# A change to a kernel

A Trainium2 kernel in Tile. Each change is traced through the code before it is run; then its result is given, and at the end why.

## The kernel

This version passes the check below. Parts that the changes do not touch are left out, as marked.

~~~python
from contextlib import ExitStack
import numpy as np
import concourse.bass as bass
import concourse.tile as tile
from concourse import bass_isa, mybir
from concourse._compat import with_exitstack
from concourse.masks import make_identity
FP = mybir.dt.float32
BF = mybir.dt.bfloat16
I32 = mybir.dt.int32
U8 = mybir.dt.uint8
HF = mybir.dt.float16
AF = mybir.ActivationFunctionType
ALU = mybir.AluOpType
AX = mybir.AxisListType
PSUM = bass.MemoryType.PSUM
DRAM = bass.MemoryType.DRAM
P = 128
D = 128
DE = 64
H = 8
EPS = 1e-5
SLOPE = 0.2
NB = 7
GT = 8
CG = 4
BLKS = 6
MORE = 2
# ... lines 29 to 38 stand in the diff
HOLD = 7
LATE = 3
R = 4
WR = 260
CH = 104
class Plan:
    def __init__(self, n, e, nb, groups):
        self.n, self.e, self.nb, self.groups = n, e, nb, groups
        at = lambda c: groups * c // 403
        ends = [at(part[-1]) for part in PARTS]
        self.parts = list(zip([0] + ends[:-1], ends))
        def means(g0, g1):
            return [
                (min(e, g1 * GT * P) - g0 * GT * P) * max(0, -(-(n - b) // nb)) / n
                for b in range(nb)
            ]
        self.tiles = [
# ... lines 56 to 62 stand in the diff
        self.fill = [
            [min(most, -(-int(most * P - m + 4.5 * m**0.5) // P)) for m in means(*part)]
            for part in self.parts[:TABS]
        ]
        self.lo = [[(most - f) * P for f in fill] for fill in self.fill]
        self.gate = max(
            g for g in range(self.parts[0][1])
            if all(m + 4.5 * m**0.5 <= lo for m, lo in zip(means(0, g), self.lo[0]))
        )
        self.rounds = []
        for p, (g0, g1) in enumerate(self.parts):
            t0 = 0
            for g in map(at, PARTS[p][:-1]):
                t = int(min(m - 4.4 * m**0.5 for m in means(g0, g)) // P) - t0
                assert t > 0
                self.rounds.append((p, g, t0, t))
# ... lines 79 to 87 stand in the diff
            else:
# ... lines 89 to 94 stand in the diff
):
    nc = tc.nc
    nb = x.shape[1]
    rows = P * nb
    T = src.shape[1]
    G = T // GT
    HALF = GT * P // 2
    const = ctx.enter_context(tc.tile_pool(name="gconst", bufs=1))
    dram = ctx.enter_context(tc.tile_pool(name="gdram", bufs=1, space=DRAM))
    tq = dram.tile([rows, D], FP, name="tq")
    tk = dram.tile([rows, D], FP, name="tk")
    tv = dram.tile([rows, D], FP, name="tv")
    acc = [dram.tile([rows + P, D], FP, name=f"acc{r}") for r in range(R)]
    srcI = const.tile([P, T], I32)
    nc.sync.dma_start(out=srcI, in_=src)
    nc.vector.tensor_scalar(srcI, srcI, rows - 1, None, op0=ALU.min)
    dstI = const.tile([P, T], I32)
    nc.sync.dma_start(out=dstI, in_=dst)
    ident = const.tile([P, P], FP)
    make_identity(nc, ident)
    below = const.tile([P, P], FP)
    nc.gpsimd.memset(below, 1.0)
    nc.gpsimd.affine_select(
        out=below, in_=below, compare_op=ALU.is_gt, fill=0.0, base=0,
        pattern=[[-1, P]], channel_multiplier=1,
    )
    spare = const.tile([P, 1], FP)
    nc.gpsimd.iota(spare, pattern=[[0, 1]], base=rows, channel_multiplier=1,
                   allow_small_or_imprecise_dtypes=True)
    eps = const.tile([P, 1], FP)
    nc.vector.memset(eps, EPS)
    def row_bcast(ap, n, name):
        t = const.tile([P, n], FP, name=name)
        nc.scalar.dma_start(out=t, in_=ap.to_broadcast([P, n]))
        return t
    b2_b = row_bcast(b2.rearrange("h o -> o h"), H, "b2_b")
    gamma_b = row_bcast(gamma, D, "gamma_b")
    beta_b = row_bcast(beta, D, "beta_b")
# ... lines 133 to 135 left out
    with tc.tile_pool(name="gprep", bufs=1) as prep, tc.tile_pool(
        name="gnodes", bufs=3
    ) as nodes, tc.tile_pool(name="gpprep", bufs=1, space=PSUM) as pprep, tc.tile_pool(
        name="gpnode", bufs=4, space=PSUM
    ) as pnode:
        zero = prep.tile([P, (nb + 1) * D], FP)
        nc.gpsimd.memset(zero, 0.0)
        for r in range(R):
            if r == 0:
                nc.scalar.dma_start(out=acc[0][rows:, :], in_=zero[:, :D])
# ... lines 146 to 149 left out
        W, WeS, bias = first_layer(nc, prep, pprep, WqT, WkT, WeT, Wv, Wn, A1, bq, bk, be, bv, bn, b1)
        nc.vector.memset(We2, 0.0)
        nc.vector.tensor_copy(We2[0:DE, 0, :], WeS[0:DE, :])
        nc.vector.tensor_copy(We2[DE:P, 1, :], WeS[DE:P, :])
        Wf = W.rearrange("k s d -> k (s d)")
        for g in range(nb // NB):
# ... lines 156 to 166 left out
            for s, t in enumerate((tq, tk, tv, acc[0][:rows, :])):
# ... lines 168 to 175 left out
    def gather(to, table, idx, t):
        nc.gpsimd.indirect_dma_start(
            out=to, out_offset=None, in_=table[:, :],
            in_offset=bass.IndirectOffsetOnAxis(ap=idx[:, t : t + 1], axis=0),
        )
    S = const.tile([P, T], FP)
    with tc.tile_pool(name="gea", bufs=3) as eap, tc.tile_pool(
# ... lines 183 to 185 left out
    ) as php, tc.tile_pool(name="gpsc", bufs=2, space=PSUM) as pscp:
        for c0 in range(0, G, CG):
            ng = min(CG, G - c0)
            nt = ng * GT
            eat = eap.tile([P, CG, HALF], FP)
            nc.sync.dma_start(out=eat[:, :ng, :], in_=ea[:, c0 : c0 + ng, :])
            psc = pscp.tile([P, CG * GT, H], FP)
            for gi in range(ng):
# ... lines 194 to 199 left out
                for h in range(2):
                    ph = php.tile([D, HALF], FP)
                    nc.tensor.matmul(ph, We2[:, h, :], eat[:, gi, :], start=True, stop=False)
# ... lines 203 to 229 left out
    t0 = n_edges // P
# ... lines 231 to 242 left out
    nc.scalar.activation(S, S, AF.Exp, bias=nmx, scale=1.0 / H, accum_out=sm)
# ... lines 244 to 247 left out
    nc.vector.tensor_scalar(S, S, rs, None, op0=ALU.mult)
# ... lines 249 to 254 left out
    ) as pTp, tc.tile_pool(name="gpo", bufs=4, space=PSUM) as pop:
        def front(g):
# ... lines 257 to 261 left out
            for q in range(GT // 4):
# ... lines 263 to 268 left out
                for i in range(4):
# ... lines 270 to 281 left out
                    sels.append(sel)
            cols = slice(g * GT, (g + 1) * GT)
# ... lines 284 to 290 left out
        def back(g, vg, sels, idx):
# ... lines 292 to 299 left out
            for i in range(GT):
                nc.gpsimd.indirect_dma_start(
                    out=acc[i % R][:, :],
                    out_offset=bass.IndirectOffsetOnAxis(ap=idx[:, i : i + 1], axis=0),
                    in_=so[:, i, :], in_offset=None, compute_op=ALU.add,
# ... lines 305 to 312 left out
    with tc.tile_pool(name="gfin", bufs=2) as fp, tc.tile_pool(name="gst", bufs=4) as stp:
        for g in range(nb // NB):
            bl = slice(g * NB, (g + 1) * NB)
            xs = fp.tile([P, NB, D], FP)
            nc.scalar.dma_start(out=xs, in_=x[:, bl, :])
            parts = fp.tile([P, R, NB, D], FP)
            for r in range(R):
                nc.sync.dma_start(
                    out=parts[:, r, :, :],
                    in_=acc[r][:rows, :].rearrange("(p b) d -> p b d", p=P)[:, bl, :],
                )
            y = fp.tile([P, NB, D], FP)
            nc.vector.tensor_add(y, parts[:, 0, :, :], parts[:, 1, :, :])
            y2 = fp.tile([P, NB, D], FP)
            nc.gpsimd.tensor_add(y2, parts[:, 2, :, :], parts[:, 3, :, :])
            nc.vector.tensor_add(y, y, y2)
            two_norms(nc, fp, stp, y, xs, gamma_b, beta_b, eps, out[:, bl, :])
def first_layer(nc, prep, pprep, WqT, WkT, WeT, Wv, Wn, A1, bq, bk, be, bv, bn, b1):
# ... lines 331 to 335 left out
    weT2 = prep.tile([D, 2, DE], FP)
# ... lines 337 to 341 left out
    W = prep.tile([D, 4, D], FP)
# ... lines 343 to 358 left out
    WeS = prep.tile([P, D], FP)
    nc.vector.tensor_copy(WeS, pe)
# ... lines 361 to 367 left out
    return W, WeS, bias
# ... lines 369 to 407 left out
def sorted_path(
    ctx, tc, plan, flag, x, xT, src, dst, dst_g, bounds, xN, ea, WqT, WkT, WeT, Wv, Wn, A1, A2,
    bq, bk, be, bv, bn, b1, b2, gamma, beta, out,
):
    nc = tc.nc
    nb = plan.nb
    T = src.shape[1]
    G = T // GT
    NBK = nb + 1
    EG = GT * P
    const = ctx.enter_context(tc.tile_pool(name="const", bufs=1))
    dram = ctx.enter_context(tc.tile_pool(name="dram", bufs=1, space=DRAM))
# ... lines 420 to 424 left out
    rtab = [dram.tile([plan.rows, WR], FP, name=f"rtab{k}") for k in range(TABS)]
# ... lines 426 to 443 left out
    for j, part in enumerate((1.0, -1.0)):
        nc.vector.tensor_scalar(
            A2s[:, H + 1 + j : H + 2 + j], A2s[:, H : H + 1], part * SLOPE / (1 - SLOPE), None,
# ... lines 447 to 453 left out
    for j, part in enumerate((1.0, -1.0)):
        nc.vector.tensor_scalar(
            b2_r[:, H + 1 + j : H + 2 + j], b2_r[:, H : H + 1], part * SLOPE / (1 - SLOPE), None,
# ... lines 457 to 463 left out
    nc.vector.memset(headsum, 0.0)
    signs = const.tile([32, 1], FP)
    nc.gpsimd.memset(signs, 1 - SLOPE)
    nc.gpsimd.affine_select(
        out=signs, in_=signs, compare_op=ALU.not_equal, fill=SLOPE - 1, base=-(H + 2),
        pattern=[[0, 1]], channel_multiplier=1,
    )
    for j in range(4):
        nc.scalar.dma_start(out=b2_c[32 * j : 32 * j + 32, :], in_=b2_d)
        nc.vector.tensor_copy(headsum[32 * j : 32 * j + 32, j : j + 1], signs)
    fmax = max(plan.tiles[k] - plan.cap // P + max(plan.fill[k]) for k in range(TABS))
    zeros = dram.tile([P, fmax, WR], FP, name="zeros")
    empty = None
    def empties(pool):
        nonlocal empty
        empty = pool.tile([P, fmax, WR], FP, name="empty")
        nc.vector.memset(empty, 0.0)
        nc.sync.dma_start(out=zeros, in_=empty)
    def fill(k, n):
        b, top = 0, plan.tiles[k]
        while b < nb:
            m = 1
            while m < n and b + m < nb and plan.fill[k][b + m] == plan.fill[k][b]:
                m += 1
            a = plan.cap // P - plan.fill[k][b]
            if a < top:
                yield b, m, a, top - a
            b += m
    def fill_piece(k, b, m, a, f, source=None):
        cap = plan.cap
        piece = nc.sync.dma_start(
            out=rtab[k][b * cap : (b + m) * cap, :]
            .rearrange("(b c) w -> b c w", b=m)[:, a * P : (a + f) * P, :]
            .rearrange("b (p k) w -> p b (k w)", p=P),
            in_=(empty if source is None else source)[:, :f, :]
            .rearrange("p (o k) w -> p o (k w)", o=1)
            .to_broadcast([P, m, f * WR]),
        ).ins
# ... lines 502 to 508 stand in the diff
    hp = pool("hid", 5)
    Wqh, bias_qh, Wkv, bias_kv = (
        wts[:, 2 * D * i : 2 * D * (i + 1)].rearrange("k (s d) -> k s d", s=2)
        for wts in [hp.tile([D, 4 * P], FP, name="hm") for _ in range(2)] for i in range(2)
    )
    ng = nb // NB
    def kv_product(xt, pool, j):
        pn = pool.tile([P, 4 * P], FP, name="ph")
        nc.tensor.matmul(
            pn[:, : 2 * D], xt[:, j, :], Wkv.rearrange("k s d -> k (s d)"), start=True, stop=True
        )
        return pn
    def kv_biased(ns, j, pn):
        nc.vector.tensor_add(
            ns[:, j, :, :], pn[:, : 2 * D].rearrange("p (s d) -> p s d", s=2), bias_kv
        )
    def kv_rows(c):
        return kvtab[c * NB * P : (c + 1) * NB * P, :].rearrange("(p b) w -> p (b w)", p=P)
    with tc.tile_pool(name="prep", bufs=1) as prep, tc.tile_pool(
        name="pprep", bufs=1, space=PSUM
    ) as pprep, tc.tile_pool(name="pnode", bufs=4, space=PSUM) as pnode:
        W, We_, bias = first_layer(
            nc, prep, pprep, WqT, WkT, WeT, Wv, Wn, A1, bq, bk, be, bv, bn, b1
        )
        nc.vector.tensor_copy(Wkv, W[:, 1:3, :])
        nc.vector.tensor_copy(bias_kv, bias[:, 1:3, :])
        xt = prep.tile([D, NB, P], FP, name="xt")
        nc.sync.dma_start(out=xt, in_=xN[:, 0, :, :])
        ns = prep.tile([P, NB, 2, D], FP, name="ns")
        for j in range(NB):
            kv_biased(ns, j, kv_product(xt, pnode, j))
        skv = prep.tile([P, NB, 3, 2, D], BF, name="skv")
        rest = ns
        for s in range(3):
            nc.vector.tensor_copy(skv[:, :, s, :, :], rest)
            if s < 2:
                less = prep.tile([P, NB, 2, D], FP, name=f"less{s}")
# ... lines 546 to 555 stand in the diff
    bad = const.tile([P, 4 + 2 * NR], FP)
    nc.vector.memset(bad, -1.0)
    blk = const.tile([P, T], BF)
    srcl = const.tile([P, T], U8)
    twin = const.tile([P, T], U8)
    start = const.tile([1, G], I32)
    chunks = [(0, min(CH, G))] + [
        (g, min(g + CH // 2, G)) for g in range(CH, G, CH // 2)
    ]
    mm = const.tile([P, 2, len(chunks)], FP)
    nc.vector.memset(mm, 0.0)
    def edges(tmp, c, size):
        g0, g1 = chunks[c]
        m = g1 - g0
        dI = tmp.tile([size, EG], I32, name="dI")
        nc.sync.dma_start(out=dI[:m, :], in_=dst_g[g0:g1, :])
        ts = slice(g0 * GT, g1 * GT)
        sI = tmp.tile([P, size * GT], I32, name="sI")
        nc.sync.dma_start(out=sI[:, : m * GT], in_=src[:, ts])
        yield
        first = tmp.tile([size, 1], FP, name="first")
        nc.vector.tensor_scalar(
            first[:m, :], dI[:m, 0:1], float(nb * P - SPAN - 1), 0.0,
            op0=ALU.min, op1=ALU.max,
        )
        db = tmp.tile([size, EG], U8, name="db")
        nc.vector.tensor_scalar(db[:m, :], dI[:m, :], first[:m, :], None, op0=ALU.subtract)
        nc.sync.dma_start(out=dtab[g0:g1, :], in_=db[:m, :])
        dl = tmp.tile([size, EG], BF, name="dl")
        nc.vector.tensor_scalar(dl[:m, :], dI[:m, :], first[:m, :], None, op0=ALU.subtract)
        row = tmp.tile([size, 1], I32, name="row")
        nc.vector.tensor_scalar(row[:m, :], first[:m, :], 3.0, None, op0=ALU.mult)
        nc.sync.dma_start(out=stab[g0:g1, :], in_=row[:m, :])
        yield
        nc.vector.tensor_reduce(mm[:m, 0, c : c + 1], dl[:m, :], AX.X, ALU.max)
        yield
        nc.vector.tensor_reduce(mm[:m, 1, c : c + 1], dl[:m, :], AX.X, ALU.min)
        nc.sync.dma_start(out=start[:, g0:g1], in_=stab[g0:g1, :].rearrange("g o -> o g"))
# ... lines 594 to 624 left out
    with tc.tile_pool(name="tmp", bufs=1) as tmp:
        for _ in edges(tmp, 0, CH):
            pass
    def spans():
        lim = const.tile([P, 2], FP)
        for i, (op, most) in enumerate(((ALU.max, SPAN - 1.0), (ALU.min, 0.0))):
            nc.vector.tensor_reduce(lim[:, i : i + 1], mm[:, i, :], AX.X, op)
            sign = 1.0 if op == ALU.max else -1.0
            nc.vector.tensor_scalar(
                bad[:, i : i + 1], lim[:, i : i + 1], sign, -sign * most, op0=ALU.mult, op1=ALU.add
            )
    node = const.tile([P, 1], FP)
    nc.vector.tensor_scalar(node, iotaP, 1.0 / 3, -1.0 / 3, op0=ALU.mult, op1=ALU.add)
    nc.vector.tensor_scalar(node, node, 1.5 * 2.0**23, None, op0=ALU.add)
    nc.vector.tensor_scalar(node, node, 1.5 * 2.0**23, None, op0=ALU.subtract)
    spare = const.tile([P, 1], FP)
    nc.vector.tensor_scalar(
        spare, node, SPAN - 0.5, -512.0, op0=ALU.is_gt, op1=ALU.mult
    )
    nc.vector.tensor_add(node, node, spare)
    above = const.tile([P, P], BF)
    nc.gpsimd.memset(above, 1.0)
    nc.gpsimd.affine_select(
        out=above, in_=above, compare_op=ALU.is_gt, fill=0.0, base=0,
        pattern=[[1, P]], channel_multiplier=-1,
    )
    rest = const.tile([P, P], BF)
    nc.vector.tensor_scalar(rest, above, -1.0, 1.0, op0=ALU.mult, op1=ALU.add)
    making = ctx.enter_context(ExitStack())
    def far(name, bufs, **k):
        return making.enter_context(tc.tile_pool(name=name, bufs=bufs, side="right", **k))
    one = far("one", 1)
    eap = far("ea", 3)
    dsp = far("dst", 2)
    wp = far("win", 2)
    kvp = far("kvs", 5)
    lp = far("plc", 2)
    ixp = far("idx", 6)
    rp = far("rec", 6)
    pkvp = far("pkv", 1, space=PSUM)
    pcp = far("pcn", 1, space=PSUM)
    late = {}
    qp = pool("qs", 3)
    slp = pool("sl", 7)
    rowp = pool("row", 2)
    op_ = pool("oht", 3)
# ... lines 671 to 677 stand in the diff
    pscp = pool("psc", 1, space=PSUM)
    psmp = pool("psm", 2, space=PSUM)
    pair = [None]
    data, ids, ohds, ohs, few, ats, idxs = {}, {}, {}, {}, {}, {}, {}
    firsts = []
# ... lines 683 to 688 stand in the diff
        nc.gpsimd.iota(placed[t], pattern=[[1, t]], base=-t * P, channel_multiplier=t,
                       allow_small_or_imprecise_dtypes=True)
    def begin(p):
        pcs[p] = pcp.tile([P, 4 * P], FP, name="pc")[:, :NBK]
        nc.tensor.matmul(
            pcs[p], ident[0:NP, p : p + 1].to_broadcast([NP, P]), firsts[0], start=True,
            stop=False, skip_group_check=True,
        )
    def make(p):
        g0, g1 = plan.parts[p]
        mine = [r for r, q in enumerate(plan.rounds) if q[0] == p]
        gates = {plan.rounds[r][1]: r for r in mine}
        def load(g):
            if g >= G:
                return
            if g % 2 == 0:
                m = min(2, G - g)
                eat = eap.tile([P, 2, EG // 2], FP)
                nc.sync.dma_start(out=eat[:, :m, :], in_=ea[:, g : g + m, :])
                pair[0] = eat
            eat = pair[0][:, g % 2, :]
            ready[g] = made_rows[0]
            row = nc.values_load(
                start[0:1, g : g + 1], engines=[mybir.EngineType.SP],
                skip_runtime_bounds_check_because="starts are held within the table on the chip",
            )
            kvs = kvp.tile([P, 2 * D], BF)
            nc.sync.dma_start(
                out=kvs,
                in_=kvtab.rearrange("n (s w) -> (n s) w", s=3)[bass.ds(row, P), :],
            )
            data[g] = eat, kvs
        def load_ids(g):
            if g >= G or g % 2:
                return
            m = min(2, G - g)
            dstb = dsp.tile([P, 2, EG], U8)
            nc.sync.dma_start(
# ... lines 727 to 733 left out
        def onehots(g):
# ... lines 735 to 746 left out
            with nc.allow_low_precision("counts of up to eight"):
# ... lines 748 to 750 left out
            row, first = ids.pop(g)
            wide = wp.tile([P, 3, 3 * P + 2], BF, name="ohd")
            for r in (slice(0, 3),) if g + 1 < G or first else (slice(0, 2), slice(2, 3)):
                to = wide[:, r, : 3 * P]
                cols = slice(3 * P * r.start, min(3 * P * r.stop, row.shape[1]))
# ... lines 756 to 758 left out
            ohds[g] = [
                wide[:, t // 3, t % 3 * P : t % 3 * P + P] for t in range(first, first + GT)
# ... lines 761 to 764 left out
                pcs[p + (g >= g1)], m, few[g], start=False, stop=False, skip_group_check=True
            )
        def before(g):
            if g >= G:
                return
            if g == g1:
                ended(gates[g])
                begin(p + 1)
            elif g in gates:
                certain(gates[g])
            if p == 0 and g == plan.gate:
                gated()
            count(g, above)
        def masked(g):
            if g >= G:
                return
            ats[g] = one.tile([P, GT, NBK], FP, name="ats")
            nc.vector.tensor_tensor(
                ats[g].rearrange("p (h t) b -> p h t b", h=2),
                pcs[p + (g >= g1)].rearrange("p (o q b) -> p o q b", o=1, q=1)
                .to_broadcast([P, 2, 4, NBK]),
                ohs.pop(g).rearrange("p h b t -> p h t b"), op=ALU.mult,
            )
        def places(g):
            if g >= G:
                return
            pos = lp.tile([P, GT], FP)
            nc.vector.tensor_reduce(pos, ats.pop(g), AX.X, ALU.add)
            idx = ixp.tile([P, GT], I32)
            nc.vector.scalar_tensor_tensor(
                idx, pos, float(plan.rows - GT), twin[:, g * GT : (g + 1) * GT],
                op0=ALU.min, op1=ALU.add,
            )
            idxs[g] = idx
        def after(g):
            if g < G:
                count(g, rest)
                few.pop(g)
# ... lines 803 to 820 stand in the diff
            nc.scalar.activation(rec[:, :, :, : 2 * D], pk, AF.Copy)
# ... lines 822 to 828 stand in the diff
            for h in range(2):
                for i in range(2):
# ... lines 831 to 839 stand in the diff
                        tc.declare_no_dep(
                            one_tile, group=f"rows{p}.{k}", reason="rows of their own"
                        )
                    for k in range(at):
# ... lines 844 to 850 stand in the diff
            if p == 0 and g == plan.gate:
                names = {"low": NP + 2 * mine[-1]}
            elif g in gates:
                row = NP + 2 * gates[g]
                names = {"low": row, "high": row + 1} if g == g1 else {"low": row}
            else:
                return
            lims[p] = [one.tile([P, NBK], FP, name=name) for name in names]
            for lim, row in zip(lims[p], names.values()):
                nc.sync.dma_start(out=lim, in_=bounds[row : row + 1, :].to_broadcast([P, NBK]))
        def worst(a, b, to, c):
            nc.vector.tensor_tensor(to, a, b, op=ALU.subtract)
            nc.vector.tensor_reduce(bad[:, c : c + 1], to, AX.X, ALU.max)
        def gated():
            low = lims.pop(p)[0]
            worst(pcs[p], low, low, 3 + 2 * NR)
        def certain(r):
            low = lims.pop(p)[0]
            worst(low, pcs[p], low, 2 + 2 * r)
        def ended(r):
            run = pcs.pop(p)
            low, over = lims.pop(p)
            worst(low, run, low, 2 + 2 * r)
            worst(run, over, over, 3 + 2 * r)
            t = plan.rounds[r][3]
            masks[r] = maskp.tile([P, nb * max(placed)], BF, name="mask")
            nc.vector.tensor_tensor(
                masks[r][:, : nb * t].rearrange("p (b t) -> p b t", t=t),
                placed[t].rearrange("p (o t) -> p o t", o=1).to_broadcast([P, nb, t]),
                over[:, :nb].rearrange("p (b o) -> p b o", o=1).to_broadcast([P, nb, t]),
                op=ALU.is_ge,
            )
        if p == 0:
            firsts.append(const.tile([NP, NBK], FP, name="firsts"))
            nc.sync.dma_start(out=firsts[0], in_=bounds[:NP, :])
            for g in range(4):
                load_ids(g)
                load(g)
# ... lines 889 to 893 left out
        for g in range(g0, g1):
# ... lines 895 to 898 left out
            pk = rows(g, 0)
# ... lines 900 to 902 left out
            evacuate(g, 0, pk)
# ... lines 904 to 906 left out
            pk = rows(g, 2)
            masked(g + 1)
            yield
            evacuate(g, 2, pk)
# ... lines 911 to 915 left out
        if p == NP - 1:
            ended(gates[g1])
    units = []
    for p, (*_, t) in enumerate(plan.rounds):
        wide = max(1, min(BLK, WIDTH // t))
        units += [
            (p, list(range(b, min(b + wide, nb))), t) for b in range(0, nb, wide)
        ]
    NU = len(units)
# ... lines 925 to 932 left out
    def spare_buffer(i):
        j = i - (NU - sum(p == NR - 1 for p, _, _ in units))
        return int(j >= 0 and j % (BLKS + MORE) % (BLKS // MORE + 1) == BLKS // MORE)
    def lags(p, nk):
# ... lines 937 to 941 left out
        return dict(
            every=max(8, L), lead=turn + 8, sources=-turn - 2 - e, turn=-turn,
            turned=-turn + 1 + e, spread=-turn + 3 + 2 * e, q=-9, onehot=-1 - e, sloped=1,
            leaky=2, scores=L + 1, above=L + 2 + e, heads=L + 3 + 2 * e, maxima=f, maximum=f + 1,
# ... lines 946 to 949 left out
    def last_lags(nk):
        L, e = 2 * nk, int(nk > 3)
        turn, f = 12 + e, L + 6 + e
        return dict(
            every=max(6, L), lead=22 + 3 * e, sources=-turn - 3, turn=-turn, turned=-turn + 2,
            spread=-turn + 5, q=-9, onehot=-2, sloped=1, leaky=2, scores=L + 1, above=L + 3,
            heads=L + 5, maxima=f, maximum=f + 1, reference=f + 2 + e, weights=f + 3 + e,
            old=f - 1, lowered=f + 6 + e, select=f + 1 + e, weigh=f + 3 + e, add=f + 5 + e,
            total=f + 4 + e + L, store=f + 7 + e + L,
        )
    def sums_of(bp):
        plans, s0, first, free, done, starts, ends = [], 19, None, ([], []), [], {}, {}
        for p, bs, t in units:
            nt = len(bs) * t
            nk = -(-nt // 4)
            o = lags(p, nk)
            if plans:
                s0 += plans[-1][4]["every"]
            mine = free[spare_buffer(len(plans))]
            held = MORE if mine is free[1] else BLKS
            load_at = mine[-held] + 1 if len(mine) >= held else 0
            lead = o["lead"] if p in starts or p == 0 else o["lead"] + LATE
            s0 = max(s0, load_at + lead - 1)
            if first is not None:
                s0 = max(s0, first - o["maxima"])
            if len(done) > 1:
                s0 = max(s0, done[-2] + 1 - o["heads"])
            load_at = max(load_at, s0 - lead)
            mine.append(s0 + o["total"] - 1)
            done.append(s0 + o["total"])
            first = s0 + o["maxima"] + 2 * nk
            starts.setdefault(p, load_at)
            ends[p] = load_at
            plans.append((nt, nk, s0, load_at, o))
        steps = {}
        def do(step, fn, *args, late=0):
            steps.setdefault(max(int(step // 1), 0), []).append((late + step % 1, fn, args))
        def load(i):
# ... lines 988 to 1004 stand in the diff
            qs = qp.tile([P, BLK, 2, D], HF, name="qs")
            nc.sync.dma_start(
                out=qs[:, : len(bs), :, :].rearrange("p b s d -> p b (s d)"),
                in_=qtab[:, bs[0] : bs[-1] + 1, :],
            )
            state[i]["qs"] = qs
        def sources(i):
            st, nt = state[i], plans[i][0]
            st["sl"] = slp.tile([P, TM], BF, name="sl")
            p, bs, t = units[i]
            if p not in masks:
                nc.vector.tensor_copy(st["sl"][:, :nt], st["rt"][:, :nt, 2 * D])
                return
            nc.vector.scalar_tensor_tensor(
                st["sl"][:, :nt], masks[p][:, bs[0] * t : (bs[-1] + 1) * t], -1e30,
                st["rt"][:, :nt, 2 * D], op0=ALU.mult, op1=ALU.add,
            )
        def turn(i):
            st, nt = state[i], plans[i][0]
            st["pT"] = late.get("turn", pscp).tile([P, 4 * P], FP, name="psc")
            nc.tensor.matmul(
                st["pT"][:nt, :P], st["sl"][:, :nt], identB, start=True, stop=True
            )
        def turned(i):
            st, nt = state[i], plans[i][0]
            st["slT"] = scp.tile([TM, P], U8, name="slT")
            nc.scalar.activation(st["slT"][:nt, :], st.pop("pT")[:nt, :P], AF.Relu)
        def put(i):
            st, nt = state[i], plans[i][0]
            st["row"] = srow.tile([TM, P], U8, name="row")
            nc.scalar.dma_start(out=st["row"][:nt, :], in_=st.pop("slT")[:nt, :])
        def spread(i):
            st, nt = state[i], plans[i][0]
            st["rowB"] = late.get("row", rowp).tile([P, TM * P], U8, name="rowB")
            nc.sync.dma_start(
                out=st["rowB"][:, : nt * P],
                in_=st.pop("row")[:nt, :].rearrange("t e -> (t e)")[None, :]
                .to_broadcast([P, nt * P]),
            )
        def onehot(i, t0, n, k):
            st = state[i]
            st["oh"][k] = op_.tile([P, 4 * P], BF, name="ohT")
            _, bs, t = units[i]
            for u in range(t0 // t, (t0 + n - 1) // t + 1):
                a, b = max(t0, u * t), min(t0 + n, (u + 1) * t)
                nc.vector.tensor_scalar(
                    st["oh"][k][:, (a - t0) * P : (b - t0) * P], st["rowB"][:, a * P : b * P],
                    iotaP, power[:, bs[u] : bs[u] + 1], op0=ALU.is_equal, op1=ALU.mult,
                )
        def hidden(i, t0, c, n, k):
# ... lines 1055 to 1065 left out
            t, j0 = units[i][2], t0
            while j0 < t0 + n:
                j1 = min(t0 + n, (j0 // t + 1) * t)
                cols = slice((j0 - t0) * P, (j1 - t0) * P)
# ... lines 1070 to 1085 left out
        def scores(i, t0, m):
# ... lines 1087 to 1094 left out
            full = sum(n == sw for _, n in sl)
            st["z"] = psc, [(0, 32 * full, sw)] + [
                (32 * q, 32 * q + 32, n) for q, (_, n) in enumerate(sl) if q >= full
# ... lines 1098 to 1106 left out
        def heads(i, t0, m):
# ... lines 1108 to 1112 left out
            for j in range(sw):
                nv = sum(n > j for _, n in sl)
# ... lines 1115 to 1121 left out
            st["S"] = scp.tile([P, TM], FP, name="S")
# ... lines 1123 to 1170 left out
        def before_it(i):
            p, bs, _ = units[i]
            if p:
                old = oldp.tile([P, BLK, D], FP, name="old")
                nc.sync.dma_start(out=old[:, : len(bs), :], in_=atab[p - 1][:, bs[0] : bs[-1] + 1, :])
                state[i]["old"] = old
        def lowered(i):
            p, bs, _ = units[i]
            here, m = refs[:, bs[0] : bs[-1] + 1], len(bs)
# ... lines 1180 to 1185 left out
        def add(i, t0, n):
            st, t = state[i], units[i][2]
# ... lines 1188 to 1194 left out
        def total(i):
            st, (p, bs, _) = state[i], units[i]
            m, psS = len(bs), st.pop("psS")
# ... lines 1198 to 1204 left out
            if min(BLK, WIDTH // plan.rounds[p][3]) == min(BLK, WIDTH // plan.rounds[p - 1][3]):
# ... lines 1206 to 1215 left out
        def store(i):
            p, bs, _ = units[i]
            nc.sync.dma_start(
                out=atab[p][:, bs[0] : bs[-1] + 1, :], in_=state.pop(i)["old"][:, : len(bs), :]
            )
        def pieces(i):
            at = list(range(0, plans[i][0], 4)) + [plans[i][0]]
            return list(zip(at[:-1], at[1:]))
        for i, (nt, nk, s0, load_at, o) in enumerate(plans):
# ... lines 1225 to 1238 left out
            do(s0 + o["above"], above_zero, i)
# ... lines 1240 to 1253 left out
        tail = plans[NU - sum(p == NR - 1 for p, _, _ in units)][3]
        closing(bp, do, tail, s0 + o["weights"], s0 + o["store"])
        order = lambda at: [(fn, args) for _, fn, args in sorted(at, key=lambda x: x[0])]
# ... lines 1257 to 1259 left out
    def closing(bp, do, s0, s1, s2):
# ... lines 1261 to 1265 left out
        def rows_x(g):
            gb["x", g] = t = late["end"].tile([P, 2, 2, WR], FP, name="rec")
# ... lines 1268 to 1327 left out
        def fetch(st):
            bl = st["bl"]
            rt = bp.tile([P, TM, WR], FP, name="rt").rearrange("p t w -> p (t w)")
            for k, (name, of) in enumerate((("hs", htab), ("part", atab[NR - 1]), ("xs", xtab))):
                st[name] = three(rt, k)
                nc.sync.dma_start(out=st[name], in_=of[:, bl, :])
            st["n1"], st["o"] = three(rt, 3), st["part"]
        def tile_y(st, k):
# ... lines 1336 to 1343 left out
            parts = [pool.tile([P, 4 * P], FP, name=name) for pool, name in pools]
            st["y", k] = [parts[j // 4][:, j % 4 * D : (j % 4 + 1) * D] for j in range(NB)]
        def diagonals(st):
            t = late["end"].tile([P, 2, 2, WR], FP, name="rec").rearrange("p a b w -> p (a b w)")
# ... lines 1348 to 1353 left out
        def joined(st):
            tile_y(st, 1)
            for j in range(NB):
                y = st["y", 1][j]
                nc.tensor.matmul(y, ident, st["hs"][:, j, :], start=(j % 4 == 0), stop=False)
                nc.tensor.matmul(
                    y, st["dg"][:, j, :], st["part"][:, j, :], start=False,
# ... lines 1361 to 1372 left out
        def stats(st, k):
# ... lines 1374 to 1381 left out
            for n, name in enumerate(("sum", "dif", "rstd", "off")):
# ... lines 1383 to 1385 left out
        def spread(st, k):
# ... lines 1387 to 1390 left out
            nc.vector.tensor_add(st["sum", k], s6[:, :, 1], s6[:, :, 4])
# ... lines 1392 to 1396 left out
        def scales(st, k):
            nc.vector.reciprocal(st["rstd", k], st["rstd", k])
            nc.vector.scalar_tensor_tensor(
                st["off", k], st["sum", k], -0.5, st["rstd", k], op0=ALU.mult, op1=ALU.mult
# ... lines 1401 to 1409 left out
        groups = [dict(bl=slice(g * NB, (g + 1) * NB)) for g in range(ng)]
        def at(s, t, fn, *args):
            if 0 <= t < ng:
                do(s, fn, groups[t], *args)
        first = s1 + 8
        for t in range(-2, ng + 3):
            s = first + t
            at(s, t + 2, fetch)
            at(s, t + 1, diagonals)
            at(s, t - 1, gained)
            at(s, t + 1, joined)
            at(s, t - 1, added)
            at(s, t, stats, 1)
            at(s, t - 3, scales, 2)
            at(s, t - 3, normed, "o", 2)
            at(s, t, spread, 1)
            at(s, t, root, 1)
            at(s, t - 2, stats, 2)
            at(s, t, scales, 1)
            at(s, t - 2, spread, 2)
            at(s, t, normed, "n1", 1)
            at(s, t - 2, root, 2)
            at(s, t - 3, leave)
# ... lines 1433 to 1438 left out
    def powers(g, q):
        most = power[:, g * NB : (g + 1) * NB]
        less = np_.tile([P, NB], FP, name="least")
        nc.vector.tensor_reduce(most, q, AX.X, ALU.max)
        nc.vector.tensor_reduce(less, q, AX.X, ALU.min)
        yield
        nc.vector.scalar_tensor_tensor(
            most, less, -1.0, most, op0=ALU.mult, op1=ALU.max
        )
        nc.vector.tensor_scalar(most, most, 2.0**-70, None, op0=ALU.max)
        bits = most.bitcast(I32)
# ... lines 1450 to 1454 left out
        nc.vector.tensor_scalar(most, most, 2.0**-14, None, op0=ALU.mult)
# ... lines 1456 to 1460 left out
    def parts3(to, rest, half):
        most = len(to) - 1
        for s in range(most + 1):
            nc.scalar.activation(to[s], rest, AF.Copy)
            yield
            if s < most:
                less = np_.tile([P, NB, 2, D], FP, name=f"less{s}")
                less = less[:, :, :half, :]
# ... lines 1469 to 1471 left out
    def tables():
# ... lines 1473 to 1483 left out
        for i, (kv, g) in enumerate(jobs):
# ... lines 1485 to 1497 left out
                    nc.vector.tensor_tensor(
                        ns[:, j - 1, :, :].rearrange("p s d -> p (s d)"), before[:, : 2 * D],
                        bias.rearrange("p s d -> p (s d)"), op=ALU.add,
                    )
                yield
            sp = np_.tile([P, NB, 3, 2, D], BF, name="sp")
            if kv:
                yield from parts3([sp[:, :, s, :, :] for s in range(3)], ns, 2)
                nc.sync.dma_start(
                    out=kv_rows(g), in_=sp.rearrange("p b s t d -> p (b s t d)")
                )
                made_rows[0] = g + 1
            else:
                sq = np_.tile([P, NB, 2, 1, D], HF, name="sq")
                yield from powers(g, ns[:, :, 0, :])
                yield from parts3([sq[:, :, s, :, :] for s in range(2)], ns[:, :, 0:1, :], 1)
                bl = slice(g * NB, (g + 1) * NB)
                nc.sync.dma_start(out=htab[:, bl, :], in_=ns[:, :, 1, :])
                nc.sync.dma_start(
                    out=qtab[:, bl, :], in_=sq.rearrange("p b s o d -> p b (s o d)")
                )
            yield
    def later():
        for c in range(1, len(chunks)):
            yield from edges(tmp, c, CH // 2)
            yield
    def covered():
        most = np_.tile([1, G], FP, name="most")
        g = 0
        while g < G:
            h = g
            while h < G and ready.get(h, ng) == ready.get(g, ng):
                h += 1
            nc.vector.memset(most[:, g:h], float(3 * NB * P * ready.get(g, ng) - P))
            g = h
        nc.vector.tensor_tensor(most, start, most, op=ALU.subtract)
        nc.vector.tensor_reduce(bad[0:1, 2 + 2 * NR : 3 + 2 * NR], most, AX.X, ALU.max)
    begun, free_at = [], 0
# ... lines 1536 to 1542 stand in the diff
        fills = []
        for k, i0, i1, source in (0, 0, 6 * min(plan.gate, plan.rounds[0][1]) - 12, None), (
            1, 60, n2 - 48, zeros
        ):
            pieces = list(fill(k, 2))
            fills += [
                (i0 + (i1 - i0) * j // len(pieces), (k, *piece, source))
                for j, piece in enumerate(pieces)
            ]
        fills = sorted(fills, key=lambda piece: piece[0])[::-1]
        tabs, made, nt = tables(), 0, 1 + (2 * ng - 1) * (NB + 7) + ng
        more, sent, ne = later(), 0, 11 * (len(chunks) - 1)
        done, r = 0, 0
        for i, _ in enumerate(_ for p in range(NP) for _ in make(p)):
            while fills and fills[-1][0] <= i:
                fill_piece(*fills.pop()[1])
            while made < nt and made * n0 < i * nt:
                next(tabs, None)
                made += 1
            while sent < ne and sent * n0 < i * ne:
                next(more, None)
                sent += 1
            if i == n1:
                for _ in tabs:
                    pass
                for _ in more:
                    pass
                spans()
                covered()
                tab_pool.close()
                steps, starts = sums_of(pool("blk", BLKS))
            if i < n1:
                continue
            while r + 1 < NR and i >= 6 * begun[r + 1]:
                r += 1
            if r + 1 < NR:
                until = starts[r] + (starts[r + 1] - starts[r]) * (i - 6 * begun[r]) / (
                    6 * (begun[r + 1] - begun[r])
                )
# ... lines 1582 to 1590 left out
        for name, of, bufs, k in (
# ... lines 1592 to 1594 left out
        ):
            late[name] = far(of, bufs, **k)
# ... lines 1597 to 1599 left out
def kernel_body(tc, n, n_edges, x, xT, src, dst, dst_g, bounds, xN, *rest):
    nc = tc.nc
    plan = Plan(n, n_edges, x.shape[1], src.shape[1] // GT)
    with tc.tile_pool(name="flag", bufs=1) as fpool:
        flag = fpool.tile([1, 1], I32)
        with ExitStack() as ctx:
            sorted_path(ctx, tc, plan, flag, x, xT, src, dst, dst_g, bounds, xN, *rest)
        other = nc.values_load(flag[0:1, 0:1], min_val=0, max_val=1)
        with tc.If(other > 0):
            with ExitStack() as ctx:
                general(ctx, tc, n_edges, x, xT, src, dst, *rest)
def kernel(**inputs):
    import concourse.bacc as bacc
    from concourse.bass_utils import run_bass_kernel_spmd as run
    a = {k.replace("L0_gnn_", ""): np.asarray(v) for k, v in inputs.items()}
    n, d = a["x"].shape
    e = a["src"].shape[0]
    nb = -(-n // (P * NB)) * NB
    groups = -(-e // (P * GT))
    ep = groups * GT * P
    plan = Plan(n, e, nb, groups)
    def padded(v, rows, fill=0):
        o = np.full((rows, *v.shape[1:]), fill, v.dtype)
# ... lines 1623 to 1626 left out
    ins = {
# ... lines 1628 to 1632 left out
        "bounds": plan.bounds(),
        "xN": x.reshape(-1, P, NB, d).transpose(3, 0, 2, 1),
        "ea": padded(a["edge_attr_64"], ep)
        .reshape(groups, 2, GT * P // 2, DE)
        .transpose(1, 3, 0, 2)
        .reshape(2 * DE, groups, GT * P // 2),
# ... lines 1639 to 1649 left out
    for name, v in ins.items():
        v = np.ascontiguousarray(v)
        arrays[f"in_{name}"] = v
        args.append(
# ... lines 1654 to 1662 left out
~~~

## The check

Each version is built for the chip and then run in the instruction-level simulator with its race detector on. The run must end, and the outputs must be finite and agree with the reference within bounds. A version can fail by a data race, a semaphore race, a deadlock, NaN or inf, wrong values, a read of memory that it has not written, or a refusal by the build. The simulator fills memory that was never written with NaN and refuses most reads of bytes that still belong to an earlier tile. Tile gives a tile its slot at its first write; tiles of one tag take their slots in the order in which the code first writes them, while other ready work may be reordered; a deadlock over slots is found when the kernel is built. The race detector takes semaphore waits and drains, with what follows from them, as order. Queue order serves between TensorE's matmuls and transposes, except in the row-tile case below; on another engine it does not order a compute instruction's write after an earlier compute instruction's read, whatever the distance. It also counts as data races, when nothing orders them, two engines on one PSUM bank and 32-partition quadrant, reads included; two matmuls from different row tiles of one tiling mode into one bank and quadrant; and two Pool instructions in which different Q7 cores both read or both write the same 16 partitions, the cores being counted from each operand's start partition. A wait on an engine's compute instruction covers its earlier compute instructions. Most reads of SBUF or PSUM bytes last written under another tensor's name are refused, padding included.

## Change 1, to the kernel above

~~~diff
--- before.py
+++ after.py
@@ -29,10 +29,12 @@
 ROWS = 3
 XA = 3
 SPAN = 42
-PARTS = (74, 140, 165), (225, 278, 307), (367, 403)
+PARTS = (74, 140, 165), (225, 261), (312,), (363,), (403,)
 NP = len(PARTS)
+TABLE = (0, 1, 0, 0, 1)
+ABOVE = (0, 0, 0, 5, 0)
 NR = sum(map(len, PARTS))
-PACE = 12
+PACE = 12.2
 TABS = 2
 WIDTH = 15
 BLK = 3
@@ -56,7 +58,9 @@
             max(-(-int(np.ceil(m + 4.4 * m**0.5)) // P) for m in means(*part))
             for part in self.parts
         ]
-        most = max(self.tiles)
+        most = max(t + above for t, above in zip(self.tiles, ABOVE))
+        assert TABLE[:TABS] == (0, 1) and not any(ABOVE[:TABS])
+        assert all(t + a <= self.tiles[k] for t, a, k in zip(self.tiles, ABOVE, TABLE))
         self.cap = most * P
         self.trash = GT * P
         self.rows = nb * self.cap + self.trash
@@ -79,9 +83,11 @@
                 t0 += t
             self.rounds.append((p, g1, t0, self.tiles[p] - t0))
     def bounds(self):
-        first = np.arange(self.nb + 1) * self.cap
-        out = [first] * NP
+        at = np.arange(self.nb + 1)
+        starts = [at * self.cap + P * t * (at < self.nb) for t in ABOVE]
+        out = starts[:]
         for p, g, t0, t in self.rounds:
+            first = starts[p]
             full = np.array([(t0 + t) * P] * self.nb + [0])
             if g < self.parts[p][1]:
                 out += [first + full, first + self.cap]
@@ -89,6 +95,11 @@
                 lo = first + np.array(self.lo[p] + [0]) if p < TABS else first
                 out += [lo, first + full + np.array([0] * self.nb + [self.trash])]
         return np.array(out, np.float32)
+    def apart(self, p, q):
+        a, b = ABOVE[p], ABOVE[q]
+        return p != q and TABLE[p] == TABLE[q] and (
+            a >= b + self.tiles[q] or b >= a + self.tiles[p]
+        )
 def general(
     ctx, tc, n_edges, x, xT, src, dst, ea, WqT, WkT, WeT, Wv, Wn, A1, A2, bq, bk, be, bv, bn, b1,
     b2, gamma, beta, out,
@@ -502,7 +513,7 @@
         if k == 0 and source is None:
             tc.declare_no_dep(piece, group="rows0.0", reason="rows that no record has reached")
             tc.add_to_no_dep_group("fill0", piece)
-    WeS = const.tile([P, 2, D], FP)
+    WeS = const.tile([P, D], FP)
     TM = max(min(BLK, WIDTH // t) * t for *_, t in plan.rounds)
     work = ctx.enter_context(ExitStack())
     pool = lambda name, bufs, **k: work.enter_context(tc.tile_pool(name=name, bufs=bufs, **k))
@@ -546,10 +557,7 @@
                 nc.vector.tensor_tensor(less, rest, skv[:, :, s, :, :], op=ALU.subtract)
                 rest = less
         nc.sync.dma_start(out=kv_rows(0), in_=skv.rearrange("p b s t d -> p (b s t d)"))
-        nc.vector.memset(WeS, 0.0)
-        for h in range(2):
-            half = slice(h * DE, (h + 1) * DE)
-            nc.vector.tensor_copy(WeS[half, h, :], We_[half, :])
+        nc.vector.tensor_copy(WeS, We_)
         for to, of in ((Wqh, W), (bias_qh, bias)):
             nc.vector.tensor_copy(to, of[:, 0:4:3, :])
     power = const.tile([P, nb], FP)
@@ -671,7 +679,7 @@
     zp_ = pool("z", 1)
     scp = pool("sc", 3)
     oldp = pool("old", 3)
-    maskp = pool("mask", 1)
+    maskp = pool("mask", 2)
     selp = pool("sel", 2)
     srow = pool("srow", 3, space=DRAM)
     php = pool("ph", 2, space=PSUM)
@@ -683,6 +691,7 @@
     pcs = {}
     ready, made_rows = {}, [1]
     masks, placed, lims = {}, {}, {}
+    tail_of = [[] for _ in plan.parts]
     last_rounds = [r for r, q in enumerate(plan.rounds) if q[1] == plan.parts[q[0]][1]]
     for t in sorted({plan.rounds[r][3] for r in last_rounds}):
         placed[t] = const.tile([P, t], FP, name=f"placed{t}")
@@ -803,18 +812,19 @@
         def rows(g, j):
             (eat, kvs), ohd = data[g], ohds[g]
             pk = pkvp.tile([P, 2, 2, 2 * D], FP, name="pkv")
+            for h in range(2):
+                for i in range(2):
+                    nc.tensor.matmul(
+                        pk[:, h, i, :], ohd[h * (GT // 2) + j + i], kvs,
+                        start=(i == 0), stop=False,
+                    )
             for i in range(2):
                 for h in range(2):
-                    t = h * (GT // 2) + j + i
+                    half = slice(h * DE, (h + 1) * DE)
                     nc.tensor.matmul(
-                        pk[:, i, h, :], ohd[t], kvs,
-                        start=(h == 0), stop=False,
+                        pk[:, h, i, :D], eat[half, (j + i) * P : (j + i + 1) * P], WeS[half, :],
+                        start=False, stop=(i == 1),
                     )
-            for i in range(2):
-                nc.tensor.matmul(
-                    pk[:, i, :, :D], eat[:, (j + i) * P : (j + i + 1) * P], WeS,
-                    start=False, stop=True,
-                )
             return pk
         def evacuate(g, j, pk):
             rec = rp.tile([P, 2, 2, WR], FP)
@@ -822,7 +832,7 @@
             nc.scalar.activation(
                 rec[:, :, :, 2 * D :],
                 srcl[:, g * GT : (g + 1) * GT]
-                .rearrange("p (h t o) -> p t h o", h=2, o=1)[:, j : j + 2, :, :]
+                .rearrange("p (h t o) -> p h t o", h=2, o=1)[:, :, j : j + 2, :]
                 .to_broadcast([P, 2, 2, WR - 2 * D]),
                 AF.Copy,
             )
@@ -831,9 +841,9 @@
                     t = h * (GT // 2) + j + i
                     nc.gpsimd.nop()
                     one_tile = nc.gpsimd.indirect_dma_start(
-                        out=rtab[p % TABS][:, :],
+                        out=rtab[TABLE[p]][:, :],
                         out_offset=bass.IndirectOffsetOnAxis(ap=idxs[g][:, t : t + 1], axis=0),
-                        in_=rec[:, i, h, :], in_offset=None,
+                        in_=rec[:, h, i, :], in_offset=None,
                     ).ins
                     at = sum(plan.rounds[r][1] <= g for r in mine)
                     for k in range(at + 1):
@@ -844,7 +854,14 @@
                         tc.declare_no_dep(
                             one_tile, group=f"loads{p}.{k}", reason="tiles that are full"
                         )
+                    for q in range(NP):
+                        for k in range(len(PARTS[q]) if plan.apart(p, q) else 0):
+                            for name in "rows", "loads":
+                                tc.declare_no_dep(
+                                    one_tile, group=f"{name}{q}.{k}", reason="other tiles"
+                                )
                     tc.add_to_no_dep_group(f"rows{p}.{at}", one_tile)
+                    tail_of[p].append(one_tile)
                     if p == 0 and g < plan.gate:
                         tc.declare_no_dep(one_tile, group="fill0", reason="not up to there yet")
         def limits(g):
@@ -988,17 +1005,28 @@
             r, bs, t = units[i]
             cap, n, m = plan.cap, plans[i][0], len(bs)
             p, _, t0, _ = plan.rounds[r]
+            t0 += ABOVE[p]
             rt = (late["blk"] if spare_buffer(i) else bp).tile([P, TM, WR], FP, name="rt")
             rows_in = nc.sync.dma_start(
                 out=rt[:, :n, :].rearrange("p (u t) w -> p u (t w)", u=m),
-                in_=rtab[p % TABS][bs[0] * cap : (bs[0] + m) * cap, :]
+                in_=rtab[TABLE[p]][bs[0] * cap : (bs[0] + m) * cap, :]
                 .rearrange("(u c) w -> u c w", u=m)[:, t0 * P : (t0 + t) * P, :]
                 .rearrange("u (p t) w -> p u (t w)", p=P),
             ).ins
             of_part = [k for k, q in enumerate(plan.rounds) if q[0] == p]
             for k in range(of_part.index(r) + 1, len(of_part)):
                 tc.declare_no_dep(rows_in, group=f"rows{p}.{k}", reason="tiles that are full")
+            for q in range(NP):
+                for k in range(len(PARTS[q]) if plan.apart(p, q) else 0):
+                    tc.declare_no_dep(rows_in, group=f"rows{q}.{k}", reason="other tiles")
             tc.add_to_no_dep_group(f"loads{p}.{of_part.index(r)}", rows_in)
+            if r == of_part[-1]:
+                for one in tail_of[p][-GT:]:
+                    tc.add_manual_dep(
+                        rows_in, one.name, mybir.DependencyInfo(
+                            mybir.DependencyClass.Sync, mybir.DependencyReason.DATA
+                        ), reason="records of the part",
+                    )
             state[i] = dict(rt=rt, hm={}, oh={}, sel={})
         def load_q(i):
             bs = units[i][1]
@@ -1536,7 +1564,7 @@
     for p, (_, g, _, t) in enumerate(plan.rounds):
         free_at = max(free_at, g)
         begun.append(free_at)
-        free_at += sum(len(bs) * t + 2.4 for q, bs, _ in units if q == p) / PACE
+        free_at += sum(len(bs) * t + 2 for q, bs, _ in units if q == p) / PACE
     with tc.manual_schedule():
         n1, n2, n3 = 6 * plan.rounds[0][1], 6 * plan.parts[1][0], 6 * G
         n0 = n1 * 9 // 10
~~~

### Trace

1. The hunks, in order.
- `PARTS` goes to five parts, so `NP` = 5 and `NR` = 3+2+1+1+1 = 8 (unchanged). `TABLE`, `ABOVE` and `PACE` are new or changed.
- `Plan`: `most` includes `ABOVE`, and two asserts are added.
- `bounds`: per-part `starts`, offset by `ABOVE` tiles.
- `apart(p, q)`: new predicate.
- `WeS` shrinks from `[P, 2, D]` to `[P, D]`.
- The zero-padded fill of `WeS` becomes one `tensor_copy(WeS, We_)`.
- `maskp` goes to 2 buffers.
- `tail_of`: new lists.
- `rows`: `pk` is indexed `[h, i]`, and the edge matmuls become four with 64 contraction rows, on `eat[half]` and `WeS[half]`.
- `evacuate`: the `srcl` view and `rec` follow `[h, i]`; the scatter goes to `rtab[TABLE[p]]`; more `declare_no_dep`; `tail_of` is filled.
- `load`: `t0 += ABOVE[p]`, table by `TABLE`, no-dep groups, manual Sync edges.
- `begun`: constant 2.4 becomes 2.

2. PSUM layout of `pk`. The shape `[P, 2, 2, 256]` fp32 is 4096 bytes a partition, two banks. `pk[:, h, i, :]` starts at byte h·2048 + i·1024, so bank = h. First loop: (h0,i0) start, bank 0, columns 0–255; (h0,i1) no start, columns 256–511; then the same for bank 1. Does (h0,i1) add onto stale data? The Trainium skill, "PSUM — Partial Sum Buffer", states that a starting matmul clears the written-bits of the whole bank on the quadrants it writes, and a later matmul overwrites where the bit is clear. All 128 partitions are written, so (h0,i1) overwrites. `start=(i == 0)` gives one start per bank.

3. Second loop. The order is (i0,h0), (i0,h1), (i1,h0), (i1,h1). h=0 reads partitions 0–63 of `eat` and `WeS`, row tile 0, and writes bank 0. h=1 reads partitions 64–127, row tile 64, and writes bank 1. Do two row tiles of one tiling mode write one bank? Bank 0 gets only row tile 0 and bank 1 only row tile 64, because `pk[:, h, ...]` and `half` share `h`. The preceding matmuls on `ohd`, `kvs` use all 128 rows, another tiling mode, so queue order serves there. Both operands start at the same partition, 0 or 64, which is a legal tile position. Columns `:D` have their bits set from step 2, so these add. `pkvp` has one buffer; the next `pk` starts with full-row matmuls into a slot released after the ScalarE copy. No conflict arises.

4. Values. Before: out[e, h, :] = Σ over 128 rows of `eat[k, e]·WeS[k, h, :]`, with zeros outside half h. That equals the sum over the 64 rows of half h of `eat·We_`, which is the new product. `tensor_copy(WeS, We_)` writes all of `[P, D]` from `first_layer`'s `[P, D]` tile, whose halves were both read before. The removed memset takes no needed wait with it. Tile t = h·4 + j + i sits at `pk[:, h, i]`, is copied whole to `rec`, and is scattered from `rec[:, h, i, :]` with `idxs[g][:, t]`. The `srcl` view `p h t o` sliced `j:j+2` on t has shape `[P, 2, 2, 1]`, and element (h, i) is column h·4 + j + i. All three agree, for j = 0 and j = 2.

5. Plan numbers. n and e are not printed. With 403 groups the parts are 165, 96, 51, 51 and 40 groups long. Tiles scale with length: if part 0 needs about 14, part 2 needs about 5 and part 1 about 9. Then part 3 takes tiles 5–9 of table 0, part 2 tiles 0–4, part 4 tiles 0–3 or so of table 1. The second assert keeps every part inside the range `tiles[k]` that `fill` and the first user cover, so `most` = `tiles[0]`. Whether the asserts hold and whether `tiles[2] <= 5` cannot be computed without n and e. If `tiles[2]` were 6, `apart` would be false and the dependencies would stay, but part 3 would overlap part 2's tile 5, with correctness resting on the trace order.

6. `bounds`. The first `NP` rows are `starts[p]`; for p = 3 block b starts at b·cap + 640, and the trash column (`at == nb`) is not shifted. `begin(p)` picks row p through `ident[0:NP]`. In the last round high = `first + full`, so `over = run − high` stays relative to the part's own start, and the mask against `placed[t]` keeps its meaning. The load adds `t0 += ABOVE[p]`, the same 5 tiles. For p ≥ `TABS` the low bound is `first`. Writer and reader agree.

7. Reuse of the tables. Table 0: parts 0, 2, 3. Table 1: parts 1, 4. Are earlier loads traced before the overwriting scatters? Part 2 starts at group 261; round 0 (gate 74) holds the low tiles. Part 3 starts at 312, against rounds of part 0 with gates 140 and 165. Part 4 starts at 363, against part 1's rounds at 225 and 261. The gaps are about 100 groups or more, while `PACE` near 12 tiles a group drains rounds at about the rate of arrival. `apart(0, 2)`, `apart(0, 3)` and `apart(1, 4)` are false, so the write-after-read edges remain. The end of the pacing loop is left out.

8. The new no-dep edges. `apart` is true only for (2, 3) and (3, 2). Part 3's scatters drop edges to `rows2.0` and `loads2.0`; part 2's loads drop edges to `rows3.0`. The bytes are disjoint per block when the counts stay within `tiles`: 0–4 against 5–9. The trash rows are common: `min(pos, rows − GT) + twin`. Padded edges fall in the last group, which is part 4 on table 1, so parts 2 and 3 would share trash rows only for edges in block `nb`; the lines that form the block are left out.

9. Does a load of part 2 still wait for part 2's records once part 3's scatters are the latest writers? `add_manual_dep(rows_in, one.name, Sync)` covers `tail_of[p][-GT:]`, the last 8 scatters. The Trainium skill, "DMA: Bandwidth & Descriptors", warns that DMAs on one queue are not ordered in completion; 8 waits cover earlier scatters through shared semaphores. There are 8 software-DMA processors, each with one semaphore, and 8 consecutive scatters match that count; how they are assigned is not printed. The loads also keep their tracked edges to `rows2.0`, which are not declared away for p = 2. If such a load is traced before its part ends, `tail_of` would be short, but `begun[r] >= g1` for a last round.

10. The direction of the manual edge. The call passes `rows_in` first and the scatter's name second. Read as "`rows_in` depends on the named instruction", it is right; reversed, it would form a cycle with the tracked edge. The printed lines do not settle it, and the reason string points to the first reading.

11. `maskp`. The mask of round r is written in `ended(r)` and read by all units of r. Parts 2, 3, 4 end at 312, 363, 403, about 50 groups apart, so two masks can be live, and two buffers are given. A third at 403 needs round 5's units finished, begun near 312. Growth is `nb * max(placed)` bf16, partly offset by 512 bytes from `WeS`; the total cannot be formed.

12. Weighing. No printed line gives a certain fault. The possible ones rank as follows: a race on `rtab[0]` between parts 2 and 3 or a part-2 load against early records, then SBUF space or the edge direction. The riskiest new access is the pair of 64-row matmuls, closed by `pk[:, h, i, :D]` tying each row tile to its own bank; the table load is closed by the Sync edges on `tail_of[p][-GT:]`. The forecast is a pass.

Verdict before the run: it passes the check (chance of passing: 62 in 100).

### Result

The version passed the check. It also gave the right result on a Trainium2 chip.

## Why change 1 passed

A near version failed with a data race:

~~~text
RaceCondition: Single-core race (core 0)
READ(rtab0_76) without proper synchronization with prior op WRITE(rtab0_76) that updates DMASW7_49 to 4992, but this READ only waited on DMASW7_49 >= 4976. Both are SDMA packets (numbered per (queue, engine) ring, over the whole run, in the order their producers registered them): prior is packet #2495 on SWDGE queue 0 (qPoolDynamic) engine 8; current is packets on HWDGE queue of SP (qSPDynamicHW) engines 0,1,2,3,4,5,6,7,8,9,10,11,12,13,14,15 (#1648 on engine 0): different DMA queues, and nothing but a waited semaphore orders packets across queues. Remedy: wait the earlier DMA's semaphore befor [cut]
[cut]
~~~

From that version to this one:

~~~diff
--- before.py
+++ after.py
@@ -692,4 +692,5 @@
     ready, made_rows = {}, [1]
     masks, placed, lims = {}, {}, {}
+    tail_of = [[] for _ in plan.parts]
     last_rounds = [r for r, q in enumerate(plan.rounds) if q[1] == plan.parts[q[0]][1]]
     for t in sorted({plan.rounds[r][3] for r in last_rounds}):
@@ -861,4 +862,5 @@
                                 )
                     tc.add_to_no_dep_group(f"rows{p}.{at}", one_tile)
+                    tail_of[p].append(one_tile)
                     if p == 0 and g < plan.gate:
                         tc.declare_no_dep(one_tile, group="fill0", reason="not up to there yet")
@@ -1019,4 +1021,11 @@
                     tc.declare_no_dep(rows_in, group=f"rows{q}.{k}", reason="other tiles")
             tc.add_to_no_dep_group(f"loads{p}.{of_part.index(r)}", rows_in)
+            if r == of_part[-1]:
+                for one in tail_of[p][-GT:]:
+                    tc.add_manual_dep(
+                        rows_in, one.name, mybir.DependencyInfo(
+                            mybir.DependencyClass.Sync, mybir.DependencyReason.DATA
+                        ), reason="records of the part",
+                    )
             state[i] = dict(rt=rt, hm={}, oh={}, sel={})
         def load_q(i):
~~~

The weak spot is table 0, which part 3 now shares with part 2 at other tiles (`ABOVE[3]` = 5). For an `apart` pair the change declares the scatters of one part free of `rows{q}.{k}` and `loads{q}.{k}`, and the loads free of `rows{q}.{k}`. The scatters are issued with `out=rtab[TABLE[p]][:, :]`, the whole table, so the other part's scatters likely replace a part's own as the tracked writers. A load freed from those is then not sure to wait for its own records.

The near version lacks the `add_manual_dep` edges and shows this: an SP-queue READ of `rtab0_76` waited `DMASW7_49 >= 4976`, while the prior Pool-queue WRITE brings it to 4992, one DMA's 16 more. The message names no part, but 4992 is 16 · 312. With eight scatters a group spread once over eight semaphores, that is a scatter of group 311, the last of part 2, so the READ is likely the last-round `rows_in` of part 2 against a late scatter of its own part.

The rule comes from the message, and the Trainium skill, "DMA: Bandwidth & Descriptors", agrees: a waited completion semaphore orders a DMA read after a DMA write on another queue; the queues themselves do not. The Sync edges from `rows_in` to `tail_of[p][-GT:]` supply that wait. Eight scatters likely reach each software-DMA semaphore once; the assignment is not printed. Other `PARTS` or input sizes: not run.

The trace in hindsight. Step 9 decided it, naming the Sync edges on `tail_of[p][-GT:]`. Its added comfort is false: "The loads also keep their tracked edges to `rows2.0`". The near version declares those away no more than this one, yet its `rtab0_76` load waited 4976 of 4992, by the count above likely the end of part 2. Step 7's gaps hold for the pairs it names (187, 147 and 102 groups at the least, counted from the gates); it does not treat parts 2 and 3, which meet at 312 with no gap and are kept apart by `ABOVE`. The result settles the asserts (step 5), edge direction (10) and space (11). Steps 5, 7, 8, 10 and 11 rested on guessed sizes or unprinted lines.

To carry over. When `declare_no_dep` frees a load from another group's scatters into the same DRAM table, check that the load still waits on the completion semaphores of its own group's last scatters, by an explicit Sync edge where the tracked one may be lost.
